# Setup staging of the rotary query weights: buffer placement, loads and ordering against the latent split and the absorbed-weight copies

A Trainium2 kernel in raw Bass, reviewed for correctness before it was run.

## The reference

~~~python
import numpy as np
import jax
import jax.numpy as jnp
def _softmax(x, axis=-1):
    return jax.nn.softmax(x, axis=axis)
def _gelu(x):
    return jax.nn.gelu(x, approximate=True)
def _silu(x):
    return jax.nn.silu(x)
def _sigmoid(x):
    return jax.nn.sigmoid(x)
def _layernorm(x, axis=-1, eps=1e-05):
    m = jnp.mean(x, axis=axis, keepdims=True)
    v = jnp.var(x, axis=axis, keepdims=True)
    return (x - m) / jnp.sqrt(v + eps)
def _scatter_add(tgt, idx, src, axis=0):
    return tgt.at[idx].add(src)
def _segment_sum(src, seg, n):
    return jax.ops.segment_sum(src, seg, n)
kernel_name = 'mk_seq_preln_d1_jaxref_r4_938cf9'
def setup_inputs(seed: int=0):
    np.random.seed(seed)
    _w = jnp.asarray
    def _L0_attn_setup():
        import jax, jax.numpy as jnp
        import numpy as np
        B, S, H = (2, 512, 512)
        NH = 16
        Q_LORA, KV_LORA = (384, 128)
        D_NOPE, D_ROPE, D_V = (128, 64, 128)
        D_QK = D_NOPE + D_ROPE
        SCALE = 1.0 / np.sqrt(D_QK)
        EPS = 1e-06
        def _freqs(seq_len):
            inv = 1.0 / 10000.0 ** (np.arange(0, D_ROPE, 2, dtype=np.float32) / D_ROPE)
            t = np.arange(seq_len, dtype=np.float32)
            f = np.outer(t, inv)
            return (jnp.asarray(np.cos(f)), jnp.asarray(np.sin(f)))
        def _rope_interleaved(x, cos, sin):
            b, s, h, d = x.shape
            xr = x.reshape(b, s, h, d // 2, 2)
            e, o = (xr[..., 0], xr[..., 1])
            c = cos[None, :, None, :]
            sn = sin[None, :, None, :]
            re = e * c - o * sn
            im = e * sn + o * c
            return jnp.stack([re, im], axis=-1).reshape(b, s, h, d)
        def _rmsnorm(x, w):
            xf = x.astype(jnp.float32)
            rms = jnp.sqrt(jnp.mean(xf * xf, axis=-1, keepdims=True) + EPS)
            return (w * (xf / rms)).astype(x.dtype)
        key = jax.random.key(seed)
        ks = jax.random.split(key, 6)
        def w(k, shape, fan_in):
            return jax.random.normal(k, shape, dtype=jnp.float32) * (1.0 / np.sqrt(fan_in))
        return {'hidden_states': jax.random.normal(ks[0], (B, S, H), dtype=jnp.float32), 'wq_a': w(ks[1], (Q_LORA, H), H), 'q_norm_w': jnp.ones((Q_LORA,), dtype=jnp.float32), 'wq_b': w(ks[2], (NH * D_QK, Q_LORA), Q_LORA), 'wkv_a': w(ks[3], (KV_LORA + D_ROPE, H), H), 'kv_norm_w': jnp.ones((KV_LORA,), dtype=jnp.float32), 'wkv_b': w(ks[4], (NH * (D_NOPE + D_V), KV_LORA), KV_LORA), 'wo': w(ks[5], (H, NH * D_V), NH * D_V)}
    _L0_attn_in = _L0_attn_setup()
    def _L0_ffn_setup():
        import jax, jax.numpy as jnp
        import numpy as np
        B, S, H, I = (1, 64, 512, 1536)
        def _quantized_matmul(x, w, scale):
            wq = w.astype(jnp.float8_e4m3fn).astype(x.dtype)
            y = jnp.einsum('bsi,io->bso', x, wq)
            return y * scale
        key = jax.random.key(seed)
        ks = jax.random.split(key, 7)
        return {'x': jax.random.normal(ks[0], (B, S, H), dtype=jnp.float32), 'gate_w': jax.random.normal(ks[1], (H, I), dtype=jnp.float32) * 0.02, 'up_w': jax.random.normal(ks[2], (H, I), dtype=jnp.float32) * 0.02, 'down_w': jax.random.normal(ks[3], (I, H), dtype=jnp.float32) * 0.02, 'gate_scale': jax.random.uniform(ks[4], (I,), dtype=jnp.float32, minval=0.5, maxval=1.5), 'up_scale': jax.random.uniform(ks[5], (I,), dtype=jnp.float32, minval=0.5, maxval=1.5), 'down_scale': jax.random.uniform(ks[6], (H,), dtype=jnp.float32, minval=0.5, maxval=1.5)}
    _L0_ffn_in = _L0_ffn_setup()
    _d = {'L0_attn_hidden_states': _L0_attn_in['hidden_states'], 'L0_attn_wq_a': _L0_attn_in['wq_a'], 'L0_attn_q_norm_w': _L0_attn_in['q_norm_w'], 'L0_attn_wq_b': _L0_attn_in['wq_b'], 'L0_attn_wkv_a': _L0_attn_in['wkv_a'], 'L0_attn_kv_norm_w': _L0_attn_in['kv_norm_w'], 'L0_attn_wkv_b': _L0_attn_in['wkv_b'], 'L0_attn_wo': _L0_attn_in['wo'], 'L0_ffn_gate_w': _L0_ffn_in['gate_w'], 'L0_ffn_up_w': _L0_ffn_in['up_w'], 'L0_ffn_down_w': _L0_ffn_in['down_w'], 'L0_ffn_gate_scale': _L0_ffn_in['gate_scale'], 'L0_ffn_up_scale': _L0_ffn_in['up_scale'], 'L0_ffn_down_scale': _L0_ffn_in['down_scale']}
    _x0 = _d['L0_attn_hidden_states']
    _d['L0_attn_hidden_states'] = jax.random.normal(jax.random.fold_in(jax.random.key(seed), 1), (8, 512, 512), dtype=_x0.dtype)
    del _x0
    return _d
def reference(L0_attn_hidden_states, L0_attn_wq_a, L0_attn_q_norm_w, L0_attn_wq_b, L0_attn_wkv_a, L0_attn_kv_norm_w, L0_attn_wkv_b, L0_attn_wo, L0_ffn_gate_w, L0_ffn_up_w, L0_ffn_down_w, L0_ffn_gate_scale, L0_ffn_up_scale, L0_ffn_down_scale):
    def _L0_attn_ref(hidden_states, wq_a, q_norm_w, wq_b, wkv_a, kv_norm_w, wkv_b, wo):
        import jax, jax.numpy as jnp
        import numpy as np
        B, S, H = (2, 512, 512)
        NH = 16
        Q_LORA, KV_LORA = (384, 128)
        D_NOPE, D_ROPE, D_V = (128, 64, 128)
        D_QK = D_NOPE + D_ROPE
        SCALE = 1.0 / np.sqrt(D_QK)
        EPS = 1e-06
        def _freqs(seq_len):
            inv = 1.0 / 10000.0 ** (np.arange(0, D_ROPE, 2, dtype=np.float32) / D_ROPE)
            t = np.arange(seq_len, dtype=np.float32)
            f = np.outer(t, inv)
            return (jnp.asarray(np.cos(f)), jnp.asarray(np.sin(f)))
        def _rope_interleaved(x, cos, sin):
            b, s, h, d = x.shape
            xr = x.reshape(b, s, h, d // 2, 2)
            e, o = (xr[..., 0], xr[..., 1])
            c = cos[None, :, None, :]
            sn = sin[None, :, None, :]
            re = e * c - o * sn
            im = e * sn + o * c
            return jnp.stack([re, im], axis=-1).reshape(b, s, h, d)
        def _rmsnorm(x, w):
            xf = x.astype(jnp.float32)
            rms = jnp.sqrt(jnp.mean(xf * xf, axis=-1, keepdims=True) + EPS)
            return (w * (xf / rms)).astype(x.dtype)
        b, s, _ = hidden_states.shape
        cos, sin = _freqs(s)
        q = hidden_states @ wq_a.T
        q = _rmsnorm(q, q_norm_w)
        q = (q @ wq_b.T).reshape(b, s, NH, D_QK)
        q_nope, q_pe = (q[..., :D_NOPE], q[..., D_NOPE:])
        kv = hidden_states @ wkv_a.T
        kv_c, k_pe = (kv[..., :KV_LORA], kv[..., KV_LORA:])
        kv_c = _rmsnorm(kv_c, kv_norm_w)
        k_pe = _rope_interleaved(k_pe[:, :, None, :], cos, sin)
        kv_x = (kv_c @ wkv_b.T).reshape(b, s, NH, D_NOPE + D_V)
        k_nope, v = (kv_x[..., :D_NOPE], kv_x[..., D_NOPE:])
        q_pe = _rope_interleaved(q_pe, cos, sin)
        qf = jnp.concatenate([q_nope, q_pe], axis=-1)
        kf = jnp.concatenate([k_nope, jnp.broadcast_to(k_pe, (b, s, NH, D_ROPE))], axis=-1)
        scores = jnp.einsum('bqhd,bkhd->bhqk', qf, kf) * SCALE
        attn = jax.nn.softmax(scores.astype(jnp.float32), axis=-1).astype(qf.dtype)
        out = jnp.einsum('bhqk,bkhd->bqhd', attn, v).reshape(b, s, NH * D_V)
        return out @ wo.T
    def _L0_ffn_ref(x, gate_w, up_w, down_w, gate_scale, up_scale, down_scale):
        import jax, jax.numpy as jnp
        import numpy as np
        B, S, H, I = (1, 64, 512, 1536)
        def _quantized_matmul(x, w, scale):
            wq = w.astype(jnp.float8_e4m3fn).astype(x.dtype)
            y = jnp.einsum('bsi,io->bso', x, wq)
            return y * scale
        gate = jax.nn.silu(_quantized_matmul(x, gate_w, gate_scale))
        up = _quantized_matmul(x, up_w, up_scale)
        fuse = gate * up
        return _quantized_matmul(fuse, down_w, down_scale)
    x = L0_attn_hidden_states
    x = x + _L0_attn_ref(_layernorm(x, axis=-1), L0_attn_wq_a, L0_attn_q_norm_w, L0_attn_wq_b, L0_attn_wkv_a, L0_attn_kv_norm_w, L0_attn_wkv_b, L0_attn_wo)
    x = x + _L0_ffn_ref(_layernorm(x, axis=-1), L0_ffn_gate_w, L0_ffn_up_w, L0_ffn_down_w, L0_ffn_gate_scale, L0_ffn_up_scale, L0_ffn_down_scale)
    return x
_drawn_inputs = setup_inputs
def setup_inputs(seed=0):
    import zlib
    import numpy as np
    out = dict(_drawn_inputs(seed))
    spreads = {'L0_attn_q_norm_w': (1.0, 0.6), 'L0_attn_kv_norm_w': (1.0, 0.2)}
    factors = {}
    for name, (base, spread) in spreads.items():
        noise = np.random.default_rng([zlib.crc32(name.encode()), seed]).standard_normal(out[name].shape)
        drawn = base * np.exp(spread * noise) if base else spread * noise
        out[name] = jnp.asarray(drawn.astype(out[name].dtype))
    for name, factor in factors.items():
        out[name] = (out[name] * factor).astype(out[name].dtype)
    return out
~~~

## The kernel before

This version failed with a data race:

~~~text
RaceCondition: Single-core race (core 0)
WRITE(arena) without proper synchronization with prior op READ(arena) which is Activation instruction #36, but this WRITE is only synchronized with Activation instructions through #34.
Prior Instruction I-5604 : ACT Activation out=[dt.float16@WPE_set+2048:[[6144, 128], [1, 1024]]] in=[dt.float32@arena_set+25216:[[27264, 128], [1, 1024]], 0, dt.float32@cst_set+410:[[412, 128], [1, 1]], 0] func=ActivationFunctionType.Copy  update:S[w_hi]++1
Current Instruction I-5608 : ACT Activation wait:S[set_chain]>=26 out=[dt.float16@arena_set+50432:[[54528, 128], [1, 384]]] in=[dt.float32@arena_set+15360:[[27264, 128], [1, 384]], 0, dt.float32@rs_s_set:[[8, 128], [1, 1]], 0] func=ActivationFunctionType.Copy  update:S[qsh]++1
~~~

Parts that the change does not touch are left out, as marked.

~~~python
from contextlib import ExitStack
import concourse.bass as bass
import numpy as np
from concourse import mybir
F32 = mybir.dt.float32
F16 = mybir.dt.float16
F8 = mybir.dt.float8e4
I32 = mybir.dt.int32
U16 = mybir.dt.uint16
ALU = mybir.AluOpType
ACT = mybir.ActivationFunctionType
AX_X = mybir.AxisListType.X
P = 128
B, S, H = 8, 512, 512
NH = 16
QL, KL = 384, 128
DN, DR, DV = 128, 64, 128
DQK = DN + DR
FF = 1536
NT = S // P
NK = H // P
NQ = QL // P
NF = FF // P
HR = DR // 2
EPS_LN = 1e-5
EPS_RMS = 1e-6
XS = 2.0**6
WS = 2.0**8
QS = 2.0**6
KS = 2.0**6
SQ = 2.0**6
VS = 2.0**8
CS = 2.0**-7
FS = 2.0**4
PBOOST = 2.0**4
EXP_SCALE = float(1.0 / np.sqrt(DQK) / (SQ * KS))
LN_BOOST = float(np.log(PBOOST))
PROJ = 1.0 / (XS * WS)
QDOWN = SQ / (QS * WS)
NA = QL + KL + DR
FC = FF // 2
NC_FF = 3 * NK * FF // FC
NC_HEADS = NH - 1
N_VO_SETUP = 2
# ... lines 45 to 50 left out
LATENTS = [("q", 0), ("q", 1), ("k", 0), ("k", 1), ("q", 2), ("k", 2), ("q", 3), ("k", 3)]
N_CT = NH + 1
CHUNK_ROT = 5
N_ROT = 2 * NT
N_ROT_FFN = 5
RSQRT_MAGIC = 0x5F3759DF
RSQRT_OPS = 12
RMS_N = RSQRT_OPS + 1
def build(nc, x, w_a, w_pe, w_nope, w_k, w_v, w_o, kv_norm_row, w_ffn, down_scale, consts, out):
    ctx = ExitStack()
    with ctx:
        def sb(name, shape, dt):
            return ctx.enter_context(nc.sbuf_tensor(name, shape, dt))
        def sem(name):
            return ctx.enter_context(nc.semaphore(name))
        WA = sb("WA", [P, 2, NK, QL + KL + DR], F16)
        WAB = sb("WAB", [P, 2, NH, QL], F16)
        WPE = sb("WPE", [P, 2, NQ, NH * DR], F16)
        WVO = sb("WVO", [P, NH, 2, H], F16)
        WFF = sb("WFF", [P, 3 * NK * FF], F16)
        W3 = WFF[:, :].rearrange("p (c w k f) -> p c w k f", c=NF, w=3, k=NK)
        WG, WU, WD = W3[:, :, 0], W3[:, :, 1], WFF[:, :].rearrange("p (c w d) -> p c w d", c=NF, w=3)[:, :, 2]
        cst = sb("cst", [P, P + 2 * NT * HR + 2 * NF + NQ + 1], F32)
        cst_at = [0]
        def const(n):
# ... lines 76 to 79 left out
        sinT = const(NT * HR).rearrange("p (t d) -> p t d", t=NT)
        gsc, usc, ncol = const(NF), const(NF), const(NQ + 1)
        bn = sb("bn", [P, NT, 6], F32)
        mv = sb("mv", [P, NT, 2], F32)
# ... lines 84 to 94 left out
        ARENA_B = 109056
# ... lines 96 to 115 left out
        PH = carve(o_pbuf + 8192, F16, 2, NT, S)
        PL = carve(o_pbuf + 16384, F16, 2, NT, S)
        XN2 = carve(o_pbuf, F32, NT, H)
        TH = carve(o_pbuf, F32, 2, S)
        GT = carve(o_pbuf + 4096, F32, 2, S)
        YT = carve(o_pbuf, F32, NT, H)
        FT = carve(o_pbuf + 8192, F32, 2, S)
        FU = carve(o_pbuf + 12288, F16, 4, 2, S)
        DSC = carve(o_pbuf + 20480, F32, H)
        o_misc = take(6656)
        CT = carve(o_misc + 4608, F16, 2, S)
        o_q = take(8192)
        QA = carve(o_q, F16, 2, 2, S)
        Q1 = carve(o_q + 4096, F16, 2, S)
        KRAW = carve(o_q, F32, NT, KL + DR)
        KN, KPE = KRAW[:, :, 0:KL], KRAW[:, :, KL:KL + DR]
        KR = carve(o_q + 3072, F32, NT, DR)
        KTR = carve(o_q + 4096, F32, 4, NT * HR)
        KPN = carve(o_q + 6144, F16, NT, 2 * DR)
        KPL = carve(o_q + 7168, F16, NT, 2 * DR)
        KPE2 = carve(o_q + 6144, F16, 2 * NT * 2 * DR)
        KT = carve(take(2048), F16, 2, S)
        KV = carve(take(2048), F16, 2, NT, KL)
        o_kab = take(2048)
        KAB = carve(o_kab, F16, 2, S)
        KA, KB = KAB[:, 0], KAB[:, 1]
        QT = carve(take(6144), F16, 2, NT, NQ, P)
        o_qpe = take(16384)
        QPE = carve(o_qpe, F16, NH, NT, 2 * DR)
        QN = carve(o_qpe + 9728, F32, NT, QL)
        JUNK = QPE.rearrange("p h t d -> p (h t d)")[:, 0:QL]
        o_xt, o_xr, o_xn = take(8192), take(8192), take(8192)
        o_pt = take(16384)
        PT = carve(o_pt, F16, 2, 2, NT, NT, P)
        TRG = carve(o_pt + 8192, F32, 2, 2, S)
        QHL = carve(o_pt + 8192, F16, 2, NT, QL)
        ROT_FFN = carve(o_pt, F32, 2, S)
        ROT_HEADS = carve(o_xt, F32, 2, S)
        WST8 = carve(o_xr, F32, 8, S)
        XT = carve(o_xt, F16, 2, NK, S)
        XR = carve(o_xr, F32, NT, H)
        XN = carve(o_xn, F32, NT, H)
        XT1 = carve(o_xn, F16, 2, NT, NK, P)
        STG = carve(o_xt, F16, 2, NT, H)
        STG_FIRST = WFF[:, 3 * NK * FF - 2 * NT * H:].rearrange("p (a t h) -> p a t h", a=2, t=NT)
        assert at[0] <= ARENA_B, at[0]
        wff32 = WFF[:, :].bitcast(F32)
        ROT_FIRST = wff32[:, NK * NA:NK * NA + 2 * S].rearrange("p (a s) -> p a s", a=2)
        WST = [WST8[:, i] for i in range(8)] + [wff32[:, NK * NA + 2 * S:NK * NA + 3 * S]]
        g_a = wff32[:, 0:NK * NA].rearrange("p (k n) -> p k n", k=NK)
        g_pe = carve(o_pt, F32, NQ, NH * DR)
        g_o = WVO.rearrange("p h a n -> p (h a n)").bitcast(F32).rearrange("p (h n) -> p h n", h=NH)
        g_nope = carve(o_pbuf, F32, NH, QL)
        o_gk = (3 * NK * FF - 2 * NT * H) // 2
        g_k = wff32[:, o_gk:o_gk + NH * KL].rearrange("p (h n) -> p h n", h=NH)
        g_kn = carve(o_qpe + 1024 + 4 * NH * KL, F32, KL)
        o_gv = (3 * NK * FF - 2 * NT * H) // 2 - NH * KL
        g_v = wff32[:, o_gv:o_gv + NH * KL].rearrange("p (h n) -> p h n", h=NH)
        f_ring = [carve(o + 4 * FC * i, F32, FC) for o in (o_xt, o_xn) for i in range(2)]
        f_a8 = [carve(o + 8 * FC + FC * i, F8, FC) for o in (o_xt, o_xn) for i in range(2)]
        f_b8 = [carve(o + FC * i, F8, FC) for o in (o_q + 6144, o_pt + 4096) for i in range(2)]
        f_b16 = [carve(o_misc + 2 * FC * i, F16, FC) for i in range(2)]
        f_clip = carve(o_misc + 4 * FC, F16, FC)
        def f_set(c):
            return c % 2 + (2 if c >= NC_HEADS else 0)
        bank = [ctx.enter_context(nc.psum_tensor(f"bank{i}", [P, 512], F32)) for i in range(4, 8)]
        SC = ctx.enter_context(nc.psum_tensor("scores", [P, 4, 512], F32))
        BQ, BC, BO, BT = bank
        OBANK = (BO, BT, BC, BO)
        OBANK_END = (BO, BT, BC, BQ)
        VBANK_END = ((BQ[:, :], BC[:, :]), (SC[:, 0], SC[:, 1]))
        RBANK = (BO[:, :], BT[:, :])
        SETUP_KBANK = (BQ, BT, BC, BO)
        KBANK = (SC[:, 0], SC[:, 1], BQ, BT)
        QBANK = (BQ, BQ, SC[:, 2], SC[:, 3])
        def any_bank(n):
            return SC[:, n, :] if n < 4 else bank[n - 4][:, :]
        s = {n: sem(n) for n in (
            "ld_const", "ld_a", "ld_pe", "ld_k", "ld_v", "ld_x", "ld_res", "ld_dsc",
            "stored", "turn", "c_cols", "k_scaled", "ab_psum", "vo_psum", "w_hi", "w_lo", "ab_cp", "ab_hi", "ab_lo",
            "f_a", "f_aw", "f_b", "f_bw", "f_clip", "f_diff", "f_free",
            "ln_chain", "set_chain", "rms_chain", "k_chain",
            "ln1_chain", "x32", "xs", "xt1", "xn", "xtp", "xth", "xtl", "qkv", "ssq",
            "kvh", "kvl", "qsh", "qsl", "kt_t", "kr", "kph", "kpl",
            "qpp", "rot4", "rot", "qpeh", "qpel",
            "lat", "qap", "qah", "qal", "mxr", "shift",
            "sp", "ex", "ph", "pl", "den", "rden", "ctp", "cth", "ctl", "outp", "outr",
            "gu", "th", "gt", "ft", "fh", "fl", "dn", "yt", "yo", "yv",
        )}
        f_ld = [sem(f"f_ld{i}") for i in range(2)]
        qt_t = [sem(f"qt_t{half}") for half in range(2)]
# ... lines 207 to 222 left out
        def tile(t):
            return slice(t * P, (t + 1) * P)
        def mul3(pe, dst, ls, rs, first, last):
            pe.matmul(dst, lhsT=ls(0), rhs=rs(0), start=first, stop=False)
            pe.matmul(dst, lhsT=ls(0), rhs=rs(1), start=False, stop=False)
            return pe.matmul(dst, lhsT=ls(1), rhs=rs(0), start=False, stop=last)
        def latent_banks(setup):
            q = [SC[:, t] for t in range(NT)] if setup else list(QBANK)
            return {"q": q, "k": list(SETUP_KBANK) if setup else list(KBANK)}
        def latents_order(setup):
            return [(w, t) for w in "kq" for t in range(NT)] if setup else LATENTS
        def GBANK(c):
            return BO if c == 1 else BQ
        def UBANK(c):
            return BT if c == 1 else BC
        def rot_buf(a, n):
            first = isinstance(a, int) and a == 0
            if n < (NT if first else N_ROT_FFN):
                return ROT_FFN[:, n % 2]
            return (ROT_FIRST if first else ROT_HEADS)[:, n % 2]
        block = ctx.enter_context(nc.Block())
        N_A, N_PE, N_AB, N_AB_FIRST = NK, NQ, NH // 4 * NQ, NQ
        N_W = N_A + N_PE + N_AB_FIRST
        SETUP_N = N_W + N_VO_SETUP
        def ab_step(m):
            hq, j = m // NQ, m % NQ
            dst = (BQ[:, :], BT[:, :], BC[:, :], BO[:, :], SC[:, 0], SC[:, 1], SC[:, 2], BQ[:, :], BT[:, :], BC[:, :],
                   BO[:, :], BT[:, :])[m]
            return hq, j, dst, lambda p: WAB[:, p, 4 * hq:4 * hq + 4, tile(j)], ncol[:, j:j + 1]
        def by_head(v):
            return v.rearrange("p (h n) -> p h n", h=4)
        def vo_step(h):
            return (BC if h == 0 else BT)[:, :], lambda p: WVO[:, h, p, :], ncol[:, NQ:NQ + 1]
        @block.sync
        def _(sp):
            for t in (0, 2):
                sp.dma_start(XN[:, t], x[0, tile(t)]).then_inc(ld_x0[t], 16)
            sp.dma_start(cst[:], consts).then_inc(s["ld_const"], 16)
            sp.dma_start(g_kn, kv_norm_row.broadcast_to((P, KL))).then_inc(s["ld_k"], 16)
            sp.dma_start(g_k, w_k).then_inc(s["ld_k"], 16)
            sp.dma_start(g_pe, w_pe).then_inc(s["ld_pe"], 16)
            for q in range(4):
                sp.dma_start(g_nope[:, 4 * q:4 * q + 4], w_nope[:, 4 * q:4 * q + 4]).then_inc(ld_nope[q], 16)
            sp.dma_start(g_v, w_v).then_inc(s["ld_v"], 16)
            def output_matrix(q):
                sp.dma_start(g_o[:, 4 * q:4 * q + 4], w_o[:, 4 * q:4 * q + 4]).then_inc(ld_o[q], 16)
            output_matrix(0)
            xb = x.rearrange("b (t p) d -> b p t d", p=P)
            ob = out.rearrange("b (t p) d -> b p t d", p=P)
            def rope_rows(i, par):
                if isinstance(i, int):
                    src = QPE[:, i].rearrange("p t d -> p (t d)")
                else:
                    src = QPE.rearrange("p h t d -> p (h t d)")[:, bass.ds(i * (NT * 2 * DR), NT * 2 * DR)]
                sp.sem_inc(s["turn"])
                sp.dma_start_transpose(Q1[:, par, :].rearrange("p (t q) -> p t q", t=NT), src).then_inc(q1_t[par], 16)
            def prob_rows_hi(g, par, half):
                two = slice(2 * half, 2 * half + 2)
                sp.wait_ge(s["ph"], NT * g + 2 * half + 2)
                sp.sem_inc(s["turn"])
                sp.dma_start_transpose(PT[:, par, 0, two].rearrange("p t k q -> p (t k) q"),
                                       PH[:, par, two, :].rearrange("p t k -> p (t k)")).then_inc(p_t[par][half], 16)
            def prob_rows_lo(g, par, half):
                two = slice(2 * half, 2 * half + 2)
                sp.wait_ge(s["pl"], 2 * g + half + 1)
                sp.sem_inc(s["turn"])
                sp.dma_start_transpose(PT[:, par, 1, two].rearrange("p t k q -> p (t k) q"),
                                       PL[:, par, two, :].rearrange("p t k -> p (t k)")).then_inc(p_t[par][half], 16)
            def head(i, base, par, ahead=True):
                g = base + i
                if ahead:
                    sp.wait_ge(s["sp"], NT * g + NT)
                    rope_rows(i + 2, par)
                prob_rows_hi(g, par, 0)
                prob_rows_lo(g, par, 0)
                prob_rows_hi(g, par, 1)
                prob_rows_lo(g, par, 1)
            def weight_chunk(c):
                sp.wait_ge(s["f_a"], c - 1)
                sp.wait_ge(s["f_b"], c - 1)
                sp.dma_start(f_ring[f_set(c)], w_ffn[:, c * FC:(c + 1) * FC]).then_inc(f_ld[c % 2], 16)
# ... lines 304 to 403 left out
        def _(pe):
            def absorbed_weights(m):
# ... lines 406 to 410 left out
                elif m < 10:
                    pe.wait_ge(s["w_lo"], N_A + N_PE + m - 6)
                else:
                    pe.wait_ge(s["ab_cp"], (1, 6)[m - 10])
# ... lines 415 to 435 left out
            def latent(which, t, setup=False):
                xt = (lambda p, k: XT[:, p, k, tile(t)]) if setup else (lambda p, k: XT1[:, p, t, k, :])
                c0, c1 = (0, QL) if which == "q" else (QL, NA)
                dst = latent_banks(setup)[which][t][:, 0:c1 - c0]
                for k in range(NK):
                    m = mul3(pe, dst, lambda p: xt(p, k), lambda p: WA[:, p, k, c0:c1], k == 0, k == NK - 1)
                m.then_inc(s["qkv"], 1)
            def setup_latents():
# ... lines 444 to 449 left out
            def rotated(a, n, dst):
                half, t = n // NT, n % NT
                for j in range(NQ):
                    m = mul3(pe, dst, lambda p: QT[:, p, t, j, :],
                             lambda p: WPE[:, p, j, half * 512:(half + 1) * 512], j == 0, j == NQ - 1)
                m.then_inc(s["qpp"], 1)
            def setup_queries_and_keys():
                for m in range(8):
                    absorbed_weights(m)
                for n in range(NT):
# ... lines 460 to 465 left out
                    rotated(0, n, SC[:, (n + 3) % NT, :])
                pe.wait_ge(s["w_lo"], N_W)
                pe.wait_ge(s["ab_cp"], 5)
                absorb(0, 0)
# ... lines 470 to 480 left out
            def absorb(h, g):
                if not (isinstance(g, int) and g == 0):
                    pe.wait_ge(s["qal"], g)
                if isinstance(h, int):
                    w = lambda p, j: WAB[:, p, h, tile(j)]
                else:
                    w = lambda p, j: WAB[:, p, :, :].rearrange("p h n -> p (h n)")[:, bass.ds(h * QL + j * P, P)]
                for j in range(NQ):
                    m = mul3(pe, BQ[:, :], lambda p: w(p, j), lambda p: QT[:, p, :, j, :], j == 0, j == NQ - 1)
                m.then_inc(s["qap"], 1)
            def scores(b, pair, par):
# ... lines 492 to 494 left out
                for t in range(NT):
# ... lines 496 to 499 left out
                    else:
                        pe.wait_ge(s["yt"], b * NT + (t - NT + 1))
                    rows = slice(DR * (t % 2), DR * (t % 2) + DR)
                    pe.matmul(SC[:, t, :], lhsT=Q1[rows, par, tile(t)], rhs=KB[rows, :], start=True, stop=False)
                for t in range(NT):
                    dst = SC[:, t, :]
                    pe.matmul(dst, lhsT=Q1[:, par, tile(t)], rhs=KA[:, :], start=False, stop=False)
                    mul3(pe, dst, lambda p: QA[:, par, p, tile(t)], lambda p: KT[:, p, :], False, True).then_inc(s["sp"], 1)
            def values(b, pair, par):
                g, n = b * NH + pair * 2 + par, b * N_CT + pair * 2 + par
# ... lines 510 to 534 left out
            def end_project_out(b, k):
                h = NH - 2 + k
                for t in range(NT):
# ... lines 538 to 541 left out
                    pe.wait_ge(s["outr"], (b * NH + NH - 2) * NT + (t + 1 if k else 0))
                    mul3(pe, OBANK_END[t][:, :], lambda p: CT[:, p, tile(t)], lambda p: WVO[:, h, p, :], True,
                         True).then_inc(s["outp"], 1)
            def end_of_attention(b):
# ... lines 546 to 555 left out
            def project_out(b, pair, par):
                g, h = b * NH + pair * 2 + par, pair * 2 + par
                if isinstance(h, int):
                    w = lambda p: WVO[:, h, p, :]
                else:
                    w = lambda p: WVO.rearrange("p h a n -> p (h a n)")[:, bass.ds(h * (2 * H) + p * H, H)]
                final = isinstance(h, int) and h == NH - 1
                n = b * N_CT + h + 1
                for t in range(NT):
# ... lines 565 to 570 left out
                    if t == 3:
                        pe.wait_ge(s["outr"], g * NT + 1)
                    mul3(pe, OBANK[t][:, :], lambda p: CT[:, p, tile(t)], w, True, True).then_inc(s["outp"], 1)
            def before(pair, par):
                return (pair, 0) if par else (pair - 1, 1)
            def head_step(b, pair, par, first=False, ahead=True, weights=False):
# ... lines 577 to 581 left out
                if weights and (pair * 2 + par + 2) % 4 == 0:
                    pe.wait_ge(s["ab_lo"], (pair * 2 + par + 2) // 4 * NQ)
                if ahead:
                    absorb(pair * 2 + par + 2, b * NH + pair * 2 + par + 2)
                if not first:
                    project_out(b, *before(pair, par))
            def attention(b, last, first):
                base = b * NH
                pe.wait_ge(s["kt_t"], b * 32 + 32)
                if first:
# ... lines 592 to 597 left out
                    absorb(2, base + 2)
                    pe.wait_ge(s["w_lo"], SETUP_N)
                    rotated_ahead(b, N_ROT_FFN)
                else:
# ... lines 602 to 712 left out
            for t in range(NT):
                x_transposes(0, t, XN)
            pe.wait_ge(s["w_lo"], N_A)
            setup_latents()
            pe.wait_ge(s["k_scaled"], 1)
# ... lines 718 to 723 left out
        def _(act):
            def absorbed_hi(m):
                act.wait_ge(s["ab_psum"], m + 1)
                _, _, src, dst, scale = ab_step(m)
                act.activation(dst(0), by_head(src), ACT.Copy, scale=scale).then_inc(s["w_hi"], 1)
            def absorbed_copy(m):
                act.wait_ge(s["ab_psum"], m + 1)
                _, _, src, _, scale = ab_step(m)
                act.activation(WST[m - N_AB_FIRST], src, ACT.Copy, scale=scale).then_inc(s["ab_cp"], 1)
            def output_hi(h):
                act.wait_ge(s["vo_psum"], h + 1)
                src, dst, scale = vo_step(h)
                act.activation(dst(0), src, ACT.Copy, scale=scale).then_inc(s["w_hi"], 1)
            def round_half(c):
                k, q = c % 2, f_set(c)
                if c == 0:
                    act.wait_ge(s["w_lo"], SETUP_N)
                act.wait_ge(f_ld[k], 16 * (c // 2) + 16)
                if c >= 2:
                    act.wait_ge(s["f_bw"], c - 1)
                act.activation(f_b8[q], f_ring[q], ACT.Copy, scale=0.5, saturate=False).then_inc(s["f_b"], 1)
            def round_rest(c):
                k, q = c % 2, f_set(c)
                act.wait_ge(s["f_a"], c + 1)
                act.activation(WFF[:, c * FC:(c + 1) * FC], f_a8[q], ACT.Copy).then_inc(s["f_aw"], 1)
                act.wait_ge(s["f_b"], c + 1)
                if c >= 2:
                    act.wait_ge(s["f_free"], c - 1)
                act.activation(f_b16[k], f_b8[q], ACT.Copy, scale=2.0).then_inc(s["f_bw"], 1)
            def x_hi(u):
                for t in range(NT):
                    act.wait_ge(s["xtp"], u * NT + t + 1)
                    act.activation(XT[:, 0, :, tile(t)], SC[:, t, :].rearrange("p (k n) -> p k n", k=NK), ACT.Copy,
                                   scale=XS).then_inc(s["xth"], 1)
            def latent(a, i, setup=False):
                which, t = latents_order(setup)[i]
                n, raw = (QL, QN[:, t, :]) if which == "q" else (KL, KRAW[:, t, :])
                src = latent_banks(setup)[which][t]
                act.wait_ge(s["qkv"], a * (2 * NT) + (i + 1))
                if not (setup and i == 0):
                    act.wait_ge(s["ssq"], a * (2 * NT) + i)
                col = 0 if which == "q" else 1
                act.activation(JUNK[:, 0:n], src[:, 0:n], ACT.Square, scale=float(PROJ / np.sqrt(n)),
                               accum_out=ss[:, t, col:col + 1]).then_inc(s["ssq"], 1)
                act.activation(raw, src[:, 0:QL if which == "q" else KL + DR], ACT.Copy).then_inc(s["lat"], 1)
            def kv_hi(a):
                if isinstance(a, int) and a == 0:
                    act.wait_ge(s["set_chain"], RMS_N)
                for t in range(NT):
                    m = act.activation(KV[:, 0, t, :], KN[:, t, :], ACT.Copy, scale=rs_s[:, t, 1:2])
                m.then_inc(s["kvh"], 1)
            def queries_hi(a, t):
                if isinstance(a, int) and a == 0:
                    act.wait_ge(s["set_chain"], 2 * RMS_N)
                elif t == 0:
                    act.wait_ge(s["rms_chain"], a * RMS_N)
                act.activation(QHL[:, 0, t, :], QN[:, t, :], ACT.Copy, scale=rs_s[:, t, 0:1]).then_inc(s["qsh"], 1)
            def kpe_hi(a):
                act.wait_ge(s["kr"], a + 1)
                for half in range(2):
                    act.activation(KPN[:, :, half * DR:(half + 1) * DR], KR, ACT.Copy).then_inc(s["kph"], 1)
            def rot_hi(a, n):
                half, t = n // NT, n % NT
                act.wait_ge(s["rot"], a * 2 * N_ROT + 2 * n + 2)
                act.activation(QPE[:, half * 8:half * 8 + 8, t, DR * (t % 2):DR * (t % 2) + DR],
                               rot_buf(a, n).rearrange("p (h d) -> p h d", h=NH // 2), ACT.Copy).then_inc(s["qpeh"], 1)
            def rotation_weights_hi(j):
                if j == 0:
                    act.wait_ge(s["ld_pe"], 16)
                    act.wait_ge(s["c_cols"], 2)
                act.activation(WPE[:, 0, j, :], g_pe[:, j, :], ACT.Copy, scale=ncol[:, j:j + 1]).then_inc(s["w_hi"], 1)
            def setup_queries_and_keys():
                for i in range(NT):
                    latent(0, i, True)
                for j in range(2):
                    rotation_weights_hi(j)
                    latent(0, NT + j, True)
                kv_hi(0)
                kpe_hi(0)
                latent(0, NT + 2, True)
                latent(0, NT + 3, True)
                rotation_weights_hi(2)
                absorbed_hi(0)
                for t in range(NT):
                    queries_hi(0, t)
                absorbed_hi(1)
                absorbed_hi(2)
                for m in range(N_AB_FIRST, 8):
                    absorbed_copy(m)
                for n in range(3):
                    rot_hi(0, n)
                act.wait_ge(s["kvl"], 1)
                act.wait_ge(s["kpl"], 1)
                qa_hi(0, 0)
                absorbed_copy(8)
                rot_hi(0, 3)
                absorbed_copy(9)
                qa_hi(1, 1)
                absorbed_copy(10)
            def qa_hi(g, par):
                act.wait_ge(s["qap"], g + 1)
                act.activation(QA[:, par, 0, :], BQ[:, :], ACT.Copy, scale=QDOWN).then_inc(s["qah"], 1)
            def probs(g, par, first):
                for t in range(NT):
                    act.wait_ge(s["shift"], NT * g + t + 1)
                    if not first and t % 2 == 0:
                        act.wait_ge(s["pl"], 2 * g - 1 + t // 2)
                    act.activation(P32[:, t, :], SC[:, t, :], ACT.Exp, scale=EXP_SCALE, bias=shift[:, t:t + 1],
                                   accum_out=esum[:, par, t:t + 1]).then_inc(s["ex"], 1)
                    act.activation(PH[:, par, t, :], SC[:, t, :], ACT.Exp, scale=EXP_SCALE,
                                   bias=shift[:, t:t + 1]).then_inc(s["ph"], 1)
            def head_step(i, base, par, first=False, ahead=True, chunk=None, weights=False):
                g = base + i
                if weights:
                    output_hi(i)
                probs(g, par, first)
                if chunk is not None:
                    round_half(chunk)
                    round_rest(chunk)
                if ahead:
                    qa_hi(g + 2, par)
            def attention(b, last, first):
                base = b * NH
                if not first:
                    act.wait_ge(s["yo"], b * NT)
                probs(base, 0, True)
                if first:
                    absorbed_copy(11)
                    output_hi(0)
# ... lines 853 to 887 left out
            def ffn(b, last, first):
                def tanh(c):
                    par = c % 2
                    act.wait_ge(s["gu"], 2 * (b * NF + c) + 1)
                    act.activation(TH[:, par, :], GBANK(c)[:, :], ACT.Tanh, scale=gsc[:, c:c + 1]).then_inc(s["th"], 1)
                def fused_hi(c):
                    act.wait_ge(s["ft"], b * NF + c + 1)
                    if c >= 4:
                        act.wait_ge(s["dn"], b * (NF - 1 + NT) + c - 3)
                    act.activation(FU[:, c % 4, 0, :], FT[:, c % 2, :], ACT.Copy).then_inc(s["fh"], 1)
                def small_work(c):
                    if c == 0:
# ... lines 900 to 933 left out
            act.wait_ge(s["ld_a"], 16)
            for k in range(N_A):
                act.activation(WA[:, 0, k, :], g_a[:, k, :], ACT.Copy, scale=WS).then_inc(s["w_hi"], 1)
            x_hi(0)
            setup_queries_and_keys()
# ... lines 939 to 943 left out
        def _(dve):
            def split_lo(dst, src, scale, hi):
                return dve.scalar_tensor_tensor(out=dst, in0=src, scalar=scale, in1=hi, op0=ALU.mult, op1=ALU.subtract)
            def weights_lo(n, src, dst, scale):
                dve.wait_ge(s["w_hi"], n + 1)
                split_lo(dst(1), src, scale, dst(0)).then_inc(s["w_lo"], 1)
            def round_chunk(c):
                k, q = c % 2, f_set(c)
# ... lines 952 to 984 left out
            LN_N = 9 + RSQRT_OPS
# ... lines 986 to 1045 left out
                    assert first + ch.n == RMS_N
                    dve.wait_ge(s["lat"], (a + 1) * 2 * NT)
            def setup_roots(col):
                dve.wait_ge(s["ssq"], (2 - col) * NT)
                ch = Chain(dve, "set_chain", (1 - col) * RMS_N)
                rsqrt(ch, ss[:, :, col], NT, EPS_RMS, at=col * NT)
                ch.link(dve.tensor_scalar(rs_s[:, :, col], rs_y[:, col * NT:col * NT + NT], QS * PROJ, None, ALU.mult))
                dve.wait_ge(s["lat"], (2 - col) * NT)
            def keys_lo(a):
                dve.wait_ge(s["kvh"], a + 1)
                for t in range(NT):
                    m = split_lo(KV[:, 1, t, :], KN[:, t, :], rs_s[:, t, 1:2], KV[:, 0, t, :])
                m.then_inc(s["kvl"], 1)
            def queries_lo(a, t):
                dve.wait_ge(s["qsh"], a * NT + t + 1)
                split_lo(QHL[:, 1, t, :], QN[:, t, :], rs_s[:, t, 0:1], QHL[:, 0, t, :]).then_inc(s["qsl"], 1)
            def rot_products(a, n, src):
                t = n % NT
                dve.wait_ge(s["qpp"], a * N_ROT + n + 1)
                if n >= 2:
                    dve.wait_ge(s["rot"], a * 2 * N_ROT + 2 * n - 2)
                pair = src.rearrange("p (h d two) -> p h d two", d=HR, two=2)
                for m, tab in enumerate((cosT, sinT)):
                    r = dve.tensor_tensor(
                        TRG[:, n % 2, m].rearrange("p (h d two) -> p h d two", d=HR, two=2), pair,
                        tab[:, t, :].unsqueeze(1).unsqueeze(3).broadcast_to((P, NH // 2, HR, 2)), ALU.mult)
                r.then_inc(s["rot4"], 1)
            def rot_lo(a, n):
                half, t = n // NT, n % NT
                heads = slice(half * 8, half * 8 + 8)
                dve.wait_ge(s["qpeh"], a * N_ROT + n + 1)
                hi, lo = (slice(DR * o, DR * o + DR) for o in (t % 2, 1 - t % 2))
                dve.tensor_tensor(QPE[:, heads, t, lo], rot_buf(a, n).rearrange("p (h d) -> p h d", h=NH // 2),
                                  QPE[:, heads, t, hi], ALU.subtract).then_inc(s["qpel"], 1)
            def output_lo(h):
                weights_lo(N_W + h, *vo_step(h))
            def absorbed_lo(m):
                _, _, src, dst, scale = ab_step(m)
                weights_lo(N_A + N_PE + m, by_head(src), dst, scale)
            def rotation_weights_lo(j):
                weights_lo(N_A + j, g_pe[:, j, :], lambda p: WPE[:, p, j, :], ncol[:, j:j + 1])
            def setup_queries_and_keys():
                setup_roots(1)
                rotation_weights_lo(0)
                rotation_weights_lo(1)
                keys_lo(0)
                setup_roots(0)
                for t in range(NT):
                    queries_lo(0, t)
                rotation_weights_lo(2)
                for m in range(N_AB_FIRST):
                    absorbed_lo(m)
                for half in range(2):
                    dve.wait_ge(qt_t[half], 32)
                for n in range(NT):
                    rot_products(0, n, SC[:, (n + 3) % NT, :])
                rot_lo(0, 0)
                rot_lo(0, 1)
                qa_lo(0, 0)
                rot_lo(0, 2)
                rot_lo(0, 3)
                cc.add(dve.scalar_tensor_tensor(out=usc, in0=usc, scalar=FS / (2 * XS * XS), in1=gsc, op0=ALU.mult,
                                                op1=ALU.mult))
                cc.wait()
                cc.link(dve.tensor_scalar(gsc, gsc, 0.5 / XS, None, ALU.mult))
                qa_lo(1, 1)
            def qa_lo(g, par):
                dve.wait_ge(s["qah"], g + 1)
                split_lo(QA[:, par, 1, :], BQ[:, :], QDOWN, QA[:, par, 0, :]).then_inc(s["qal"], 1)
            def maxima(g):
                for t in range(NT):
                    dve.wait_ge(s["sp"], NT * g + t + 1)
                    dve.tensor_reduce(mx[:, t:t + 1], SC[:, t, :], AX_X, ALU.max).then_inc(s["mxr"], 1)
                    dve.wait_ge(s["mxr"], NT * g + t + 1)
                    dve.tensor_scalar(shift[:, t:t + 1], mx[:, t:t + 1], -EXP_SCALE, LN_BOOST, ALU.mult,
                                      ALU.add).then_inc(s["shift"], 1)
            def sums_of_head(g, par):
                dve.wait_ge(s["ex"], NT * g + NT)
                dve.tensor_scalar(dsum[:], esum[:, par, :], KS * VS * CS, None, ALU.mult).then_inc(s["den"], 1)
                dve.wait_ge(s["den"], g + 1)
                dve.reciprocal(rden[:], dsum[:]).then_inc(s["rden"], 1)
# ... lines 1127 to 1282 left out
            cc = Chain(dve, "c_cols", 0)
            cc.add(dve.tensor_scalar(ncol[:, 0:NQ], ncol[:, 0:NQ], WS, None, ALU.mult))
            cc.add(dve.tensor_scalar(ncol[:, NQ:NQ + 1], ncol[:, NQ:NQ + 1], VS, None, ALU.mult))
            cc.wait()
            for k in range(N_A):
                weights_lo(k, g_a[:, k, :], lambda p, k=k: WA[:, p, k, :], WS)
            x_lo(0)
            setup_queries_and_keys()
# ... lines 1291 to 1295 left out
        def _(pool):
# ... lines 1297 to 1317 left out
            def keys_rotated_lo(a):
                pool.wait_ge(s["kph"], a * 2 + 2)
                twice = lambda v: v.unsqueeze(2).broadcast_to((P, NT, 2, DR))
                pool.tensor_tensor(KPL.rearrange("p t (two d) -> p t two d", two=2), twice(KR), twice(KPN[:, :, 0:DR]),
                                   ALU.subtract).then_inc(s["kpl"], 1)
            def head(g, par):
# ... lines 1324 to 1413 left out
def _tables():
    inv = 1.0 / 10000.0 ** (np.arange(0, DR, 2, dtype=np.float32) / DR)
    f = np.outer(np.arange(S, dtype=np.float32), inv)
    return {
# ... lines 1418 to 1421 left out
def kernel(**inputs):
# ... lines 1423 to 1426 left out
    def add(name, a):
        a = np.ascontiguousarray(a)
        arrays[name] = a
        args.append(nc.dram_tensor(name, a.shape, mybir.dt.from_np(a.dtype), kind="ExternalInput").ap())
# ... lines 1431 to 1436 left out
    add("w_a", rows(np.concatenate([w["wq_a"], w["wkv_a"]]).T))
    add("w_pe", rows(wq_b[:, DN:].reshape(NH * DR, QL).T))
    add("w_nope", wq_b[:, :DN].transpose(1, 0, 2))
    add("w_k", wkv_b[:, :DN].transpose(1, 0, 2))
# ... lines 1441 to 1449 left out
    args.append(nc.dram_tensor("out", (B, S, H), F32, kind="ExternalOutput").ap())
# ... lines 1451 to 1454 left out
~~~

## The change

The change takes the third slice of the staged rotary query weights out of the area that the high and low halves of the query latents (`QHL`) share. It puts that slice in the upper half of the `o_xr` area, which is idle at that stage. The load becomes two DMAs on one semaphore, and the ScalarE conversion waits for both. Because the absorbed-weight copies later reuse the same bytes, ScalarE waits for the last rotary weight split before it writes there.

~~~diff
--- before.py
+++ after.py
@@ -162,9 +162,10 @@
         wff32 = WFF[:, :].bitcast(F32)
         ROT_FIRST = wff32[:, NK * NA:NK * NA + 2 * S].rearrange("p (a s) -> p a s", a=2)
         WST = [WST8[:, i] for i in range(8)] + [wff32[:, NK * NA + 2 * S:NK * NA + 3 * S]]
         g_a = wff32[:, 0:NK * NA].rearrange("p (k n) -> p k n", k=NK)
-        g_pe = carve(o_pt, F32, NQ, NH * DR)
+        g_pe01 = carve(o_pt, F32, 2, NH * DR)
+        g_pe = [g_pe01[:, 0], g_pe01[:, 1], carve(o_xr + 4096, F32, NH * DR)]
         g_o = WVO.rearrange("p h a n -> p (h a n)").bitcast(F32).rearrange("p (h n) -> p h n", h=NH)
         g_nope = carve(o_pbuf, F32, NH, QL)
         o_gk = (3 * NK * FF - 2 * NT * H) // 2
         g_k = wff32[:, o_gk:o_gk + NH * KL].rearrange("p (h n) -> p h n", h=NH)
@@ -259,9 +260,10 @@
                 sp.dma_start(XN[:, t], x[0, tile(t)]).then_inc(ld_x0[t], 16)
             sp.dma_start(cst[:], consts).then_inc(s["ld_const"], 16)
             sp.dma_start(g_kn, kv_norm_row.broadcast_to((P, KL))).then_inc(s["ld_k"], 16)
             sp.dma_start(g_k, w_k).then_inc(s["ld_k"], 16)
-            sp.dma_start(g_pe, w_pe).then_inc(s["ld_pe"], 16)
+            sp.dma_start(g_pe01, w_pe[:, 0:2]).then_inc(s["ld_pe"], 16)
+            sp.dma_start(g_pe[2], w_pe[:, 2]).then_inc(s["ld_pe"], 16)
             for q in range(4):
                 sp.dma_start(g_nope[:, 4 * q:4 * q + 4], w_nope[:, 4 * q:4 * q + 4]).then_inc(ld_nope[q], 16)
             sp.dma_start(g_v, w_v).then_inc(s["ld_v"], 16)
             def output_matrix(q):
@@ -788,11 +790,11 @@
                 act.activation(QPE[:, half * 8:half * 8 + 8, t, DR * (t % 2):DR * (t % 2) + DR],
                                rot_buf(a, n).rearrange("p (h d) -> p h d", h=NH // 2), ACT.Copy).then_inc(s["qpeh"], 1)
             def rotation_weights_hi(j):
                 if j == 0:
-                    act.wait_ge(s["ld_pe"], 16)
+                    act.wait_ge(s["ld_pe"], 32)
                     act.wait_ge(s["c_cols"], 2)
-                act.activation(WPE[:, 0, j, :], g_pe[:, j, :], ACT.Copy, scale=ncol[:, j:j + 1]).then_inc(s["w_hi"], 1)
+                act.activation(WPE[:, 0, j, :], g_pe[j], ACT.Copy, scale=ncol[:, j:j + 1]).then_inc(s["w_hi"], 1)
             def setup_queries_and_keys():
                 for i in range(NT):
                     latent(0, i, True)
                 for j in range(2):
@@ -808,8 +810,10 @@
                     queries_hi(0, t)
                 absorbed_hi(1)
                 absorbed_hi(2)
                 for m in range(N_AB_FIRST, 8):
+                    if m == 5:
+                        act.wait_ge(s["w_lo"], N_A + N_PE)
                     absorbed_copy(m)
                 for n in range(3):
                     rot_hi(0, n)
                 act.wait_ge(s["kvl"], 1)
@@ -1082,9 +1086,9 @@
             def absorbed_lo(m):
                 _, _, src, dst, scale = ab_step(m)
                 weights_lo(N_A + N_PE + m, by_head(src), dst, scale)
             def rotation_weights_lo(j):
-                weights_lo(N_A + j, g_pe[:, j, :], lambda p: WPE[:, p, j, :], ncol[:, j:j + 1])
+                weights_lo(N_A + j, g_pe[j], lambda p: WPE[:, p, j, :], ncol[:, j:j + 1])
             def setup_queries_and_keys():
                 setup_roots(1)
                 rotation_weights_lo(0)
                 rotation_weights_lo(1)
~~~

## The check

The check is the build for the chip, then a run in the instruction-level simulator with its race detector on. The run must end, and the outputs must be finite and agree with the reference within bounds. The ways it can end:

A. it passes
B. a data race: two accesses to the same memory (SBUF, PSUM or DRAM) that nothing orders, a PSUM bank conflict among them
C. a semaphore race: a wait that different increments can meet, or an increment or clear that is not ordered with a wait and can change what the wait sees
D. deadlock or hang: instructions wait on each other for ever, whether the build finds the cycle, the simulator stops, or the run times out
E. NaN or inf turns up in an output or on the way
F. wrong values: finite, but they differ from the reference by more than the check allows
G. a read of memory that was never written or still holds another tile's data, or an access out of bounds
H. the build refuses the kernel: no space, an operand or instruction that the hardware rules do not allow, or a check of the builder such as low-precision accumulation
I. the chip stops the program with an error

## The review, before the run

**Layout.** The `take` sizes sum to 109056 bytes. They give `o_qpe`=51712, `o_xt`=68096, `o_xr`=76288, `o_xn`=84480 and `o_pt`=92672. The old `g_pe` reached `o_pt`+12288 and `QHL` starts at `o_pt`+8192, which is byte 100864, as in the reported race. Now `g_pe01` ends at `o_pt`+8192, so it clears both `QHL` and `TRG`. `g_pe[2]` fills `o_xr`+4096 to `o_xr`+8192 and ends exactly at `XN`. This is safe in the code shown.

**Load.** Two DMAs each add 16 to `ld_pe`, and `act.wait_ge(s["ld_pe"], 32)` needs both. The slices `w_pe[:, 0:2]` and `w_pe[:, 2]` match `[P, 2, 1024]` and `[P, 1024]`. DVE reads `g_pe[j]` only after `w_hi`, so it is ordered behind the load through ScalarE.

**Reuse of `o_xr`.** `WST[2]` and `WST[3]` (m=5 and 6) lie on `g_pe[2]`, while `WST[0]` and `WST[1]` lie below it. `w_lo` reaches `N_A + N_PE` = 7 at `rotation_weights_lo(2)`, which itself waits for `w_hi` >= 7. The new wait therefore covers the DVE read and, through it, the ScalarE read and the DMA write.

**Deadlock.** Before its seventh `w_lo`, DVE needs `ssq` 8, `lat` 8, `kvh` 1, `qsh` 4 and `w_hi` 7. ScalarE issues all of these before m=5. PE's visible wait for m=7 is `w_lo` >= 8, which is also fed by earlier work. No cycle appears.

**Other reuse.** `TRG` overwrites `QHL` only after DVE waits on both `qt_t`. `ROT_FFN` lies on `g_pe[0]`, but it is filled from products that DVE makes after its weight splits. `rot_hi` writes over `QN` and `JUNK` only behind `rot`, which follows the query splits. These are safe as far as the code is shown.

**Least trust: `QN[:, 3]` between two ScalarE instructions.** In setup the latents run k0..k3, then q0..q3. `latent(0, 7)` issues a Square that increments `ssq` to 8, then a Copy that writes `QN[:, 3, :]` and increments `lat` to 8. `queries_hi(0, 3)` reads `QN[:, 3, :]` on the same engine.

Its only wait is `act.wait_ge(s["set_chain"], 2 * RMS_N)`, that is 26. On DVE, `setup_roots(0)` starts from `ssq` >= 8 and makes link 26. Only afterwards does it execute `dve.wait_ge(s["lat"], (2 - col) * NT)`. So `set_chain` 26 proves the last Square finished, but not the Copy behind it.

The old error message agrees. Its prior operation is `rotation_weights_hi(2)`, #36, and the instruction just before that is this Copy, #35. At `queries_hi(0, 0)`, #38, ScalarE was synchronized only through #34, the Square. That point already follows `absorbed_hi(0)`, so its `ab_psum` >= 1 wait did not help either.

`queries_hi(0, 1)` to `(0, 3)` repeat the same `set_chain` wait and add nothing. Slices 0 to 2 are covered, since their Copies precede #34. Slice 3 is #35, read by #41, and the change does not touch this path.

The detector already treated program order on ScalarE as no ordering. The code elsewhere guards its own read-after-write too: `act.wait_ge(s["f_b"], c + 1)` precedes the read of `f_b8`. The Trainium skill's page "VectorE: DVE Perf Modes" likewise says a same-engine read-after-write needs a semaphore.

`kv_hi(0)` escapes the same fault. `latent(0, 5)` has waited for `ssq` >= 5, which lies behind the last key Copy. The query side has no later latent to play that part. DVE's `queries_lo` is safe because it comes after the `lat` wait.

**Numerics.** The same values are multiplied by the same `ncol` columns, so nothing changes.

Chances: A 9%, B 83%, C 1%, D 2%, E 1%, F 2%, G 1%, H 1%, I 0%.

Forecast: B

## The result

The version failed with a data race.

~~~text
RaceCondition: Single-core race (core 0)
READ(arena) without proper synchronization with prior op WRITE(arena) which is Activation instruction #35, but this READ is only synchronized with Activation instructions through #34.
Prior Instruction I-5604 : ACT Activation out=[dt.float32@arena_set+16512:[[27264, 128], [1, 384]]] in=[dt.float32@scores_set+1536:[[2048, 128], [1, 384]], 0, 1, 0] func=ActivationFunctionType.Copy  update:S[lat]++1
Current Instruction I-5615 : ACT Activation wait:S[set_chain]>=26 out=[dt.float16@arena_set+51584:[[54528, 128], [1, 384]]] in=[dt.float32@arena_set+16512:[[27264, 128], [1, 384]], 0, dt.float32@rs_s_set+6:[[8, 128], [1, 1]], 0] func=ActivationFunctionType.Copy  update:S[qsh]++1
~~~

## The repair

A later version passed the same check. Against the failing version:

~~~diff
--- before.py
+++ after.py
@@ -771,18 +771,19 @@
             def kv_hi(a):
                 if isinstance(a, int) and a == 0:
                     act.wait_ge(s["set_chain"], RMS_N)
                 for t in range(NT):
                     m = act.activation(KV[:, 0, t, :], KN[:, t, :], ACT.Copy, scale=rs_s[:, t, 1:2])
                 m.then_inc(s["kvh"], 1)
             def queries_hi(a, t):
                 if isinstance(a, int) and a == 0:
                     act.wait_ge(s["set_chain"], 2 * RMS_N)
+                    act.wait_ge(s["lat"], 2 * NT)
                 elif t == 0:
                     act.wait_ge(s["rms_chain"], a * RMS_N)
                 act.activation(QHL[:, 0, t, :], QN[:, t, :], ACT.Copy, scale=rs_s[:, t, 0:1]).then_inc(s["qsh"], 1)
             def kpe_hi(a):
                 act.wait_ge(s["kr"], a + 1)
                 for half in range(2):
                     act.activation(KPN[:, :, half * DR:(half + 1) * DR], KR, ACT.Copy).then_inc(s["kph"], 1)
             def rot_hi(a, n):
                 half, t = n // NT, n % NT
~~~

## Why

The change cured the race reported before it. The run then stopped on a second race, in lines the diff does not touch.

**The two accesses.** The prior operation writes `arena_set+16512` in fp32 units, which is byte 66048. `QN` starts at `o_qpe + 9728` = 61440, and each slice takes `QL` × 4 = 1536 bytes, so 66048 is `QN[:, 3]`. Its source is `scores_set+1536`, which is `SC[:, 3]`, and it updates `lat`. It is therefore the Copy in `latent(0, 7, True)`:

`act.activation(raw, src[:, 0:QL if which == "q" else KL + DR], ACT.Copy).then_inc(s["lat"], 1)`

The current instruction reads the same bytes. It writes `arena_set+51584` in fp16, which is byte 103168. That is `QHL` at 100864 plus three slices of 768 bytes, so it is `queries_hi(0, 3)`.

**Why nothing orders them.** For `a == 0` the reader's only wait is `act.wait_ge(s["set_chain"], 2 * RMS_N)`, or 26. VectorE makes link 26 in `setup_roots(0)`, which begins with `dve.wait_ge(s["ssq"], (2 - col) * NT)`, or `ssq` >= 8.

The eighth `ssq` increment comes from the last Square, #34. The Copy behind it, #35, signals `lat` instead. VectorE waits for `lat` >= 8 only after the last link, so `set_chain` 26 says nothing about #35. That gives the tool's "through #34".

Calls 0 to 2 read slices whose Copies precede #34, so they pass. Call 3 reads the slice that #35 writes, and it is the first to fail.

**Relation to the earlier failure.** There the first of the four calls wrote `QHL` over the third `g_pe` slice, which #36 had read. That call too was synchronized only through #34. The simulator stopped there and never reached call 3. The change moved the slice to `o_xr + 4096`, so call 0 passed and the weak wait appeared three instructions later.

**The repair.** The one added line is `act.wait_ge(s["lat"], 2 * NT)`. In setup each of the eight latents raises `lat` once, after its Copy. A value of 8 therefore means that #35 has completed. This is a real order on the producer's own completion, so it cures the fault.

The line cannot deadlock, because all eight Copies come before it in ScalarE's order and none of them waits on `queries_hi`. The `set_chain` wait is still needed for `rs_s`, which VectorE writes.

The `g_pe` move, the split load and the wait on `w_lo` have nothing to do with this race. They were still wanted: `lat` 8 covers only through #35, so by the same counting the `lat` line alone in the earlier version would leave #36 unordered (not run).

**Not settled.** Much of the steady path for `a` > 0 is left out. That it is ordered rests on the later version passing, not on lines that can be read here.

## On a chip

Harm is possible in principle, since a stale `QN[:, 3]` would give wrong query latents, but it looks unlikely at this distance because five other ScalarE instructions stand between the write and the read. The Trainium skill's page "VectorE: DVE Perf Modes" says that a same-engine read-after-write without a semaphore can read stale data, yet also that one intervening VectorE instruction removed the effect. For a ScalarE tensor write followed by a ScalarE tensor read at this distance that page gives no measurement, so only the checker's objection is proved.

## The review in hindsight

The review was right in letter, line, slice and mechanism. The deciding step was to ask which ScalarE instruction `set_chain` 26 really proves complete: "So `set_chain` 26 proves the last Square finished, but not the Copy behind it."

It then used the old message as evidence about a path that the change leaves alone. It placed #34 as the Square, #35 as the Copy and #36 as `rotation_weights_hi(2)`, and counted forward to "Slice 3 is #35, read by #41". The run confirms the write as #35 and the limit at #34. Its message prints no engine number for the read, though the addresses identify it as slice 3.

It also explained why `kv_hi(0)` escapes by the later wait on `ssq` >= 5, and the run passed that point.

One small flaw: it cited the skill page for the rule on same-engine reads, and left out that the measured cases are mostly VectorE's and that an intervening instruction removed the effect there. This affects the question of harm on a chip, not the forecast.

## What to carry to other kernels

When a race report says that an access is synchronized only through some instruction, apply that limit to every operand of the waiting instruction and of those that repeat its wait. Moving the one buffer that was named leaves the weak wait in place.

When a producer signals two semaphores in turn, such as one for a statistic and one for the data copy, a result derived from the first does not prove the second. Wait on the semaphore that the writer of the data itself raises, on the same engine too.

The last item of a sequence needs its own check, because no later item's wait covers it.
